# A change to a kernel

A Trainium2 kernel in raw Bass. Each change is traced through the code before it is run; then its result is given, and at the end why.

## The inputs

From the reference program:

~~~python
kernel_name = 'mk_seq_postln_d1_jaxref_r8_af33ec'
_drawn_inputs = setup_inputs
def setup_inputs(seed: int=0):
    np.random.seed(seed)
    _w = jnp.asarray
    def _L0_attn_setup():
        import jax, jax.numpy as jnp
        import numpy as np
        B, S, D = (4, 512, 128)
        key = jax.random.key(seed)
        ks = jax.random.split(key, 7)
        scale = 1.0 / np.sqrt(D)
        return {'x': jax.random.normal(ks[0], (B, S, D), dtype=jnp.float32), 'W_in': jax.random.normal(ks[1], (D, D), dtype=jnp.float32) * scale, 'W_select': jax.random.normal(ks[2], (D, D), dtype=jnp.float32) * scale, 'W_gate': jax.random.normal(ks[3], (D, D), dtype=jnp.float32) * scale, 'W_out': jax.random.normal(ks[4], (D, D), dtype=jnp.float32) * scale, 'W_delta': jax.random.normal(ks[5], (D, D), dtype=jnp.float32) * scale, 'log_a': jax.random.normal(ks[6], (D,), dtype=jnp.float32) * 0.1}
    _L0_attn_in = _L0_attn_setup()
    def _L0_ffn_setup():
        import jax, jax.numpy as jnp
        import numpy as np
        TOPK = 8
        BN_EPS = 1e-05
        key = jax.random.key(seed)
        ks = jax.random.split(key, 5)
        b, n, d = (2, 128, 128)
        h, nk, kd = (8, 32, 128)
        ne = nk * nk
        scale = 0.02
        return {'inputs': jax.random.normal(ks[0], (b, n, d), jnp.float32), 'gamma': jnp.ones((d,), jnp.float32), 'beta': jnp.zeros((d,), jnp.float32), 'w_q': jax.random.normal(ks[1], (2 * h * kd, d), jnp.float32) * scale, 'keys': jax.random.normal(ks[2], (h, nk, 2, kd), jnp.float32) * scale, 'key_in': jax.random.normal(ks[3], (ne, d), jnp.float32) * scale, 'key_out': jax.random.normal(ks[4], (ne, d), jnp.float32) * scale}
    _L0_ffn_in = _L0_ffn_setup()
    _d = {'L0_attn_x': _L0_attn_in['x'], 'L0_attn_W_in': _L0_attn_in['W_in'], 'L0_attn_W_select': _L0_attn_in['W_select'], 'L0_attn_W_gate': _L0_attn_in['W_gate'], 'L0_attn_W_out': _L0_attn_in['W_out'], 'L0_attn_W_delta': _L0_attn_in['W_delta'], 'L0_attn_log_a': _L0_attn_in['log_a'], 'L0_ffn_gamma': _L0_ffn_in['gamma'], 'L0_ffn_beta': _L0_ffn_in['beta'], 'L0_ffn_w_q': _L0_ffn_in['w_q'], 'L0_ffn_keys': _L0_ffn_in['keys'], 'L0_ffn_key_in': _L0_ffn_in['key_in'], 'L0_ffn_key_out': _L0_ffn_in['key_out']}
    _x0 = _d['L0_attn_x']
    _d['L0_attn_x'] = jax.random.normal(jax.random.fold_in(jax.random.key(seed), 1), (4, 1024, 128), dtype=_x0.dtype)
    del _x0
    return _d
def setup_inputs(seed=0):
    import zlib
    import numpy as np
    out = dict(_drawn_inputs(seed))
    spreads = {'L0_ffn_gamma': (1.0, 0.6), 'L0_ffn_beta': (0.0, 0.8)}
    factors = {'L0_attn_log_a': 7.388,
     'L0_ffn_w_q': 8.0,
     'L0_ffn_keys': 8.0,
     'L0_ffn_key_in': 8.0,
     'L0_ffn_key_out': 8.0}
    for name, (base, spread) in spreads.items():
        noise = np.random.default_rng([zlib.crc32(name.encode()), seed]).standard_normal(out[name].shape)
        drawn = base * np.exp(spread * noise) if base else spread * noise
        out[name] = jnp.asarray(drawn.astype(out[name].dtype))
    for name, factor in factors.items():
        out[name] = (out[name] * factor).astype(out[name].dtype)
    return out
~~~

## The kernel

This version passes the check below. Parts that the changes do not touch are left out, as marked.

~~~python
from contextlib import ExitStack
import concourse.bass as bass
from concourse import mybir
ALU = mybir.AluOpType
ACT = mybir.ActivationFunctionType
AX_X = mybir.AxisListType.X
F32 = mybir.dt.float32
F16 = mybir.dt.float16
U16 = mybir.dt.uint16
U32 = mybir.dt.uint32
I32 = mybir.dt.int32
P = 128
LN_EPS = 1e-5
BN_EPS = 1e-5
W_SCALE = 2.0 ** 14
RANK = 4096.0
CODE_BASE = 128
EXP_CAP = 40.0
LAG = 2
def seqffn_kernel(nc, x, w_in, w_select, w_gate, w_out, w_delta, log_a, gamma, beta, w_q, keys,
                  key_in, key_out, out):
    B, S, D = x.shape
    H, NK, _, KD = keys.shape
    NE = NK * NK
    TOPK = 8
    T = B * S // P
    CH = 4
    CW = CH * P
    NCH = T // CH
    RING = 4
    ROW_CH = S // CW
    ROWS = 2 * H
    RH = 2 * H
    NCAND = 20
    SL = H * TOPK
    NS = T // 2
    SW = 2 * P
    NI, NJ = 64, 16
    GL = 6
    GELU_STEP = (0,) + tuple(range(1, NS - 2, 2))
    JR = NJ // 2
    assert D == P and KD == P and NK == 32 and H == 8 and NE == NI * NJ
    x_v = x.rearrange("b (n p e) d -> p (b n) e d", p=P, e=2)
    out_v = out.rearrange("b (n p e) d -> p (b n) e d", p=P, e=2)
    with ExitStack() as ctx:
        def sb(name, shape, dt=F32):
            return ctx.enter_context(nc.sbuf_tensor(name, shape, dt))
        def sem(name):
            return ctx.enter_context(nc.semaphore(name))
        psum = ctx.enter_context(nc.psum_tensor("psum", [P, 8 * 512], F32))
        def bank(i):
            return psum[:, i * 512:(i + 1) * 512]
# ... lines 53 to 66 left out
        WIDE = NCH * CW
# ... lines 68 to 103 left out
        XW, YW = P * NI // 2, P * NJ // 2
# ... lines 105 to 108 left out
        AW = NJ * P
        at_pn = XW + 3 * YW
        pn = arena[:, at_pn:at_pn + 3 * AW].rearrange("p (u j w) -> p u j w", u=3, j=NJ)
        at_gl = at_pn + 3 * AW
        gl = arena[:, at_gl:at_gl + GL * AW].rearrange("p (u j w) -> p u j w", u=GL, j=NJ)
        zf = nat[:, 0:CH, :]
        st2 = sb("st2", [P, CH, 6])
# ... lines 116 to 136 left out
        names = """iota_done ld_w ld_wout ld_keys ld_experts ld_rest ld_x0 ld_x1 ld_x2 ld_x3 ld_x4 ld_x5 ld_x6 ld_x7 c_ident c_iota
# ... lines 138 to 141 left out
            xn_done sim_mm sims_ready vals_done idx_done ixf_done cand_done top_done dif_done ex_done
            lo_done code_done dt_done sgn_done hi_done hi_copied picked_done exk_done codes_done z_done zinv_done
            wk_done whi_done wlo_done conv_done lists_mm lists_evac hoty_done hot_done
            p_mm p_evac g_mm gelu_done a_done a_tail y2_mm zf_done st2_done mv2_done sd2 rstd2_done nmr2_done
            out_done stored""".split()
        s = {n: sem(n) for n in names}
        def p_base(m, hf):
            return 0 if m * 2 + hf in (2 * NS - 3, 2 * NS - 1) else b_p
        W_GROUPS = ((0, 4), (4, 5), (5, 9), (9, 13), (13, 17))
        block = ctx.enter_context(nc.Block())
        def wait(eng, name, value):
            if value <= 0:
                return
            eng.wait_ge(s[name], value)
        def by_parity(cols):
            return cols.rearrange("d (m p e) -> d m e p", p=P, e=2)
        @block.sync
        def _(sp_eng):
            for c in range(NCH):
                sp_eng.dma_start(x1[:, c * CH:(c + 1) * CH, :].rearrange("p (m e) d -> p m e d", e=2),
                                 x_v[:, 2 * c:2 * c + 2]).then_inc(s[f"ld_x{c}"], 16)
                if c == 0:
                    for n, w in enumerate((w_delta, w_in, w_select, w_gate)):
                        sp_eng.dma_start(nat[:, n, :], w).then_inc(s["ld_w"], 16)
            for g in range(2):
                sp_eng.dma_start(nat[:, 5 + 2 * g:7 + 2 * g, :],
                                 keys[4 * g:4 * g + 4].rearrange("h k p d -> (h k) p d")).then_inc(s["ld_keys"], 16)
            sp_eng.dma_start(wq[:, :, :], w_q.rearrange("(r k) d -> k r d", k=P)).then_inc(s["ld_keys"], 16)
            for b in range(2):
                half = slice(64 * b, 64 * b + 64)
                sp_eng.dma_start(nat[half, 9:17, :],
                                 key_in.rearrange("(i c b) d -> b i c d", c=JR, b=2)[b]).then_inc(s["ld_experts"], 16)
                sp_eng.dma_start(ko[half, :, :],
                                 key_out.rearrange("(i j) d -> i j d", j=NJ)).then_inc(s["ld_experts"], 16)
            out_q = outb.rearrange("p (m e) d -> p m e d", e=2)
            for q in range(NCH - 1):
                wait(sp_eng, "out_done", q + 1)
                sp_eng.dma_start(out_v[:, 2 * q:2 * q + 2], out_q).then_inc(s["stored"], 16)
            for u in range(2):
                sp_eng.wait_ge(s["out_done"], NCH + u)
                sp_eng.dma_start(out_v[:, NS - 2 + u], out_q[:, u]).then_inc(s["stored"], 16)
            sp_eng.wait_ge(s["stored"], 16 * (NCH + 1))
        @block.gpsimd
        def _(pool):
# ... lines 186 to 194 left out
            def update(c):
                k = c % RING
                wait(pool, "sel_done", c + 1)
                wait(pool, "tin_done", c + 1)
                pool.tensor_tensor(tin[:, k], sel[:, k], tin[:, k], ALU.mult).then_inc(s["upd_done"], 1)
            for c in range(NCH):
                update(c)
            pool.wait_ge(s["rstd1_done"], 1)
            for c in (6, 7):
                for n in range(c * CH, (c + 1) * CH):
                    end = pool.tensor_scalar(x1[:, n, :], x1[:, n, :], mv1[:, n:n + 1, 0], rstd1[:, n:n + 1],
                                             ALU.subtract, ALU.mult)
                end.then_inc(s["nrm_pool"], 1)
            def candidate_sums(m):
                wait(pool, "vals_done", m * 2 + 2)
                wait(pool, "top_done", m)
                wait(pool, "dt_done", m)
                vx, vy = vals[:, 0], vals[:, 1]
                pool.tensor_tensor(cand[:, :, 0:8], vx[:, :, 0:1].to_broadcast([P, RH, 8]), vy, ALU.add)
                pool.tensor_tensor(cand[:, :, 8:12], vx[:, :, 1:2].to_broadcast([P, RH, 4]), vy[:, :, 0:4], ALU.add)
                pool.tensor_tensor(cand[:, :, 12:16].rearrange("p h (a b) -> p h a b", a=2),
                                   vx[:, :, 2:4].unsqueeze(3).to_broadcast([P, RH, 2, 2]),
                                   vy[:, :, 0:2].unsqueeze(2).to_broadcast([P, RH, 2, 2]), ALU.add)
                pool.tensor_tensor(cand[:, :, 16:20], vx[:, :, 4:8], vy[:, :, 0:1].to_broadcast([P, RH, 4]),
                                   ALU.add).then_inc(s["cand_done"], 1)
                wait(pool, "cand_done", m + 1)
                wait(pool, "ex_done", m)
                pool.tensor_tensor(dif[:, :, :], cand[:, :, :], cand[:, :, 0:1].to_broadcast([P, RH, NCAND]),
                                   ALU.subtract).then_inc(s["dif_done"], 1)
            def candidate_codes(m):
                wait(pool, "idx_done", m * 2 + 2)
                pool.tensor_copy(iyf[:, :, :], idx[:, 1])
                pool.tensor_scalar(ixf[:, :, :], idx[:, 0], float(CODE_BASE), float(NK), ALU.add, ALU.mult).then_inc(
                    s["ixf_done"], 1)
                wait(pool, "ixf_done", m + 1)
                wait(pool, "hi_done", m)
                iy = iyf[:, :, :]
                pool.tensor_tensor(code[:, :, 0:8], ixf[:, :, 0:1].to_broadcast([P, RH, 8]), iy, ALU.add)
                pool.tensor_tensor(code[:, :, 8:12], ixf[:, :, 1:2].to_broadcast([P, RH, 4]), iy[:, :, 0:4], ALU.add)
                pool.tensor_tensor(code[:, :, 12:16].rearrange("p h (a b) -> p h a b", a=2),
                                   ixf[:, :, 2:4].unsqueeze(3).to_broadcast([P, RH, 2, 2]),
                                   iy[:, :, 0:2].unsqueeze(2).to_broadcast([P, RH, 2, 2]), ALU.add)
                pool.tensor_tensor(code[:, :, 16:20], ixf[:, :, 4:8], iy[:, :, 0:1].to_broadcast([P, RH, 4]),
                                   ALU.add).then_inc(s["code_done"], 1)
            def over_eighth(m):
                wait(pool, "top_done", m + 1)
                wait(pool, "sgn_done", m)
                pool.tensor_tensor(above[:, :, :], cand[:, :, :], top[:, :, 7:8].to_broadcast([P, RH, NCAND]),
                                   ALU.subtract).then_inc(s["dt_done"], 1)
            def halves(m):
                wait(pool, "lists_mm", m)
                wait(pool, "wk_done", m + 1)
                flat = wk[:, :, :].rearrange("p h k -> p (h k)")
                pool.tensor_copy(lists[:, 2, :], flat).then_inc(s["whi_done"], 1)
                wait(pool, "whi_done", m + 1)
                pool.tensor_tensor(lists[:, 3, :], flat, lists[:, 2, :], ALU.subtract).then_inc(s["wlo_done"], 1)
            def weigh(m):
                wait(pool, "p_evac", m * 2 + 2)
                wait(pool, "gelu_done", (m // 2 + 1) * JR)
                for r in range(4):
                    js = slice(4 * r, 4 * r + 4)
                    pool.tensor_tensor(gl[:, m % GL, js], pn[:, m % 3, js], gl[:, m % GL, js],
                                       ALU.mult).then_inc(s["a_done"], 1)
            for m in range(NS + 1):
                if m < NS:
                    candidate_sums(m)
                if m == NS:
                    weigh(NS - 3)
                if m >= 1:
                    halves(m - 1)
                if 3 <= m < NS:
                    weigh(m - 3)
                if m == NS:
                    weigh(NS - 2)
                if m < NS:
                    candidate_codes(m)
                    over_eighth(m)
        @block.scalar
        def _(act):
            act.dma_start(cols[:, 0:1], log_a.rearrange("(d o) -> d o", o=1)).then_inc(s["ld_rest"], 16)
            act.dma_start(cols[:, 1:2], gamma.rearrange("(d o) -> d o", o=1)).then_inc(s["ld_rest"], 16)
            act.dma_start(cols[:, 2:3], beta.rearrange("(d o) -> d o", o=1)).then_inc(s["ld_rest"], 16)
            act.dma_start(nat[:, 4, :], w_out).then_inc(s["ld_wout"], 16)
            def weights_out(g):
                lo, hi = W_GROUPS[g]
                act.wait_ge(s["w_trn"], g + 1)
                act.activation(trn[:, lo:hi, :], b_w[g][:, 0:(hi - lo) * P], ACT.Copy,
                               scale=0.25 if g == 1 else 1.0).then_inc(s["w_evac"], 1)
            act.wait_ge(s["ld_rest"], 48)
            act.activation(a_base[:, :], cols[:, 0:1], ACT.Sigmoid).then_inc(s["c_cols"], 1)
            act.wait_ge(s["c_cols"], 1)
            act.mul(neg_a[:, :], a_base[:, :], -1.0).then_inc(s["c_nega"], 1)
            weights_out(0)
            weights_out(1)
            for c in range(NCH + 1):
                if c < NCH:
                    wait(act, "z_delta", c + 1)
                    act.activation(zd[:, c], b_delta[c % 2], ACT.Copy).then_inc(s["z_out"], 1)
                if c >= 1:
                    wait(act, "zc_done", c)
                    act.activation(ln1[:, c - 1], ln1[:, c - 1], ACT.Exp).then_inc(s["e_done"], 1)
# ... lines 296 to 325 left out
            def norm_here(c):
                act.wait_ge(s["nmr1_done"], 1)
                for n in range(c * CH, (c + 1) * CH):
                    end = act.activation(x1[:, n, :], x1[:, n, :], ACT.Identity, bias=nmr1[:, n:n + 1],
                                         scale=rstd1[:, n:n + 1])
                end.then_inc(s["nrm_act"], 1)
# ... lines 332 to 340 left out
            def normed(m):
                wait(act, "sim_mm", m * 2)
                act.activation(xn[:, :, :].rearrange("d t (g e) -> d t g e", e=2),
                               x1T[:, m * SW:(m + 1) * SW].rearrange("d (e t g) -> d t g e", e=2, t=2),
                               ACT.Identity, bias=bsc[:, 1:2], scale=bsc[:, 0:1]).then_inc(s["xn_done"], 1)
            def sims_out(m):
                for t in range(2):
                    wait(act, "sim_mm", m * 2 + (t + 1))
                    wait(act, "idx_done", m * 2 - 3 + t)
                    act.activation(sims[:, m % 2, t].rearrange("p r k -> p (r k)"), b_sim[t], ACT.Copy).then_inc(
                        s["sims_ready"], 1)
            def exps(m):
                wait(act, "dif_done", m + 1)
                wait(act, "lo_done", m)
                act.activation(ex[:, :], dif[:, :, :].rearrange("p h c -> p (h c)"), ACT.Exp).then_inc(s["ex_done"], 1)
            def low_halves(m):
                wait(act, "ex_done", m + 1)
                wait(act, "picked_done", m)
                act.activation(words16[:, :, :, 0], ex16, ACT.Copy).then_inc(s["lo_done"], 1)
            def high_copied(m):
                wait(act, "hi_done", m + 1)
                wait(act, "picked_done", m)
                act.activation(words16[:, 1, :, 1], words16[:, 0, :, 1], ACT.Copy).then_inc(s["hi_copied"], 1)
            def signs(m):
                wait(act, "dt_done", m + 1)
                wait(act, "hi_done", m)
                act.activation(sgn[:, :], above[:, :, :].rearrange("p h c -> p (h c)"), ACT.Sign).then_inc(s["sgn_done"], 1)
            def convert(m):
                wait(act, "codes_done", m + 1)
                wait(act, "lists_mm", m)
                act.activation(lists[:, 0:2, :], codes[:, :, :], ACT.Copy).then_inc(s["conv_done"], 1)
            def lists_out(m):
                wait(act, "lists_mm", m + 1)
                wait(act, "hot_done", m * 2)
                act.activation(listsT[:, :, :, :].rearrange("p h f t -> p f h t"),
                               b_lists.rearrange("p (f h t) -> p f h t", f=4, h=2), ACT.Copy).then_inc(s["lists_evac"], 1)
            def p_out(m, hf):
                wait(act, "p_mm", m * 2 + hf + 1)
                if hf == 0:
                    wait(act, "a_done", (m - 2) * 4)
                src = psum[:, p_base(m, hf) * 512:(p_base(m, hf) + 2) * 512].rearrange("p (t g j) -> p j t g", t=2, j=NJ)
                dst = pn[:, m % 3].rearrange("p j (t g) -> p j t g", t=2)[:, :, :, 32 * hf:32 * hf + 32]
                act.activation(dst, src, ACT.Copy, scale=1.0 / W_SCALE).then_inc(s["p_evac"], 1)
            def gelus(q):
                wait(act, "y2_mm", q * 2 - 4)
                for r in range(JR):
                    if r == 2:
                        signs(GELU_STEP[q])
                    wait(act, "g_mm", q * JR + (r + 1))
                    act.activation(gl[:, (2 * q) % GL:(2 * q) % GL + 2, 2 * r:2 * r + 2, :].rearrange("p m j w -> p j m w"),
                                   b_g[r % 2].rearrange("p (j m w) -> p j m w", j=2, m=2), ACT.Gelu).then_inc(
                                       s["gelu_done"], 1)
            def spread2(q):
                wait(act, "mv2_done", q + 1)
                wait(act, "nmr2_done", q)
                wait(act, "out_done", q)
                act.activation(rstd2[:, :], mv2[:, :, 1], ACT.Sqrt, bias=eps[:, 0:1]).then_inc(s["sd2"], 1)
            def norm_out(q):
                wait(act, "nmr2_done", q + 1)
                wait(act, "stored", q * 16)
                for t in range(CH):
                    end = act.activation(outb[:, t, :], zf[:, t, :], ACT.Identity, bias=nmr2[:, t:t + 1],
                                         scale=rstd2[:, t:t + 1])
                end.then_inc(s["out_done"], 1)
            def spread2_half(u):
                n = slice(2 * u, 2 * u + 2)
                act.wait_ge(s["mv2_done"], NCH + u)
                act.wait_ge(s["out_done"], NCH - 1)
                act.activation(rstd2[:, n], mv2[:, n, 1], ACT.Sqrt, bias=eps[:, 0:1]).then_inc(s["sd2"], 1)
            def norm_out_half(u):
                act.wait_ge(s["nmr2_done"], NCH + u)
                act.wait_ge(s["stored"], 16 * (NCH - 1))
                for t in range(2 * u, 2 * u + 2):
                    end = act.activation(outb[:, t, :], zf[:, t, :], ACT.Identity, bias=nmr2[:, t:t + 1],
                                         scale=rstd2[:, t:t + 1])
                end.then_inc(s["out_done"], 1)
            normed(0)
            sims_out(0)
            normed(1)
            for m in range(NS + 1):
                if m >= 1:
                    high_copied(m - 1)
                if m >= 2:
                    p_out(m - 2, 0)
                if m < NS:
                    exps(m)
                if m >= 1:
                    convert(m - 1)
                if m < NS:
                    low_halves(m)
                if m >= 1:
                    lists_out(m - 1)
                if m >= 2:
                    p_out(m - 2, 1)
                if m + 1 < NS:
                    sims_out(m + 1)
                if m + 2 < NS:
                    normed(m + 2)
                if m in GELU_STEP:
                    gelus(GELU_STEP.index(m))
                if m >= 5 and m % 2:
                    spread2(m // 2 - 2)
                if m < NS and m not in GELU_STEP:
                    signs(m)
                if m >= 6 and m % 2 == 0:
                    norm_out(m // 2 - 3)
            spread2(NCH - 2)
            p_out(NS - 1, 0)
            p_out(NS - 1, 1)
            norm_out(NCH - 2)
            for u in range(2):
                spread2_half(u)
                norm_out_half(u)
        @block.vector
        def _(dve):
            dve.wait_ge(s["c_iota"], 1)
            dve.tensor_copy(iota[:, :, :], iota_i[:, :, :]).then_inc(s["iota_done"], 1)
            def evac_x(c):
                wait(dve, "xT_mm", c + 1)
                dve.tensor_copy(by_parity(xT[:, c]), b_xT[c % 2].rearrange("d (m e p) -> d m e p", m=2, e=2)).then_inc(
                    s["xT_evac"], 1)
            def capped(c):
                wait(dve, "z_out", c + 1)
                dve.tensor_scalar(ln1[:, c], zd[:, c], EXP_CAP, None, ALU.min).then_inc(s["zc_done"], 1)
            def softplus(c):
                wait(dve, "ln_done", c + 1)
                dve.scalar_tensor_tensor(out=zd[:, c], in0=ln1[:, c], scalar=1e-4, in1=zd[:, c], op0=ALU.max,
                                         op1=ALU.max).then_inc(s["sp_done"], 1)
            def scan(c):
                k = c % RING
                wait(dve, "upd_done", c + 1)
                wait(dve, "decay_done", c + 1)
                wait(dve, "scan_done", c)
                dve.tensor_tensor_scan(states[:, k], b_decay, tin[:, k],
                                       0.0 if c % ROW_CH == 0 else states[:, k - 1, CW - 1:CW],
                                       ALU.mult, ALU.add).then_inc(s["scan_done"], 1)
            def gate_out(c):
                k = c % RING
                wait(dve, "gate_done", c + 1)
                wait(dve, "scan_done", c + 1)
                wait(dve, "y1_mm", c + 1 - RING)
                dve.scalar_tensor_tensor(out=outg[:, k], in0=gate[:, k], scalar=1.0, in1=states[:, k], op0=ALU.add,
                                         op1=ALU.mult).then_inc(s["gated"], 1)
            def add_y(c):
                wait(dve, "y1_mm", c + 1)
                mine = x1[:, c * CH:(c + 1) * CH, :]
                dve.tensor_tensor(mine, b_y1[c % 2].rearrange("p (t d) -> p t d", t=CH), mine, ALU.add).then_inc(s["x1_sum"], 1)
                wait(dve, "x1_sum", c + 1)
                for t in range(CH):
                    dve.bn_stats(st1[:, c * CH + t, :], x1[:, c * CH + t, :]).then_inc(s["st1_done"], 1)
# ... lines 491 to 507 left out
            dve.wait_ge(s["mv1_done"], 3)
            dve.tensor_scalar(mv1[:, :, 0], mv1[:, :, 0], 0.5, None, ALU.mult).then_inc(s["mv1_done"], 1)
            dve.scalar_tensor_tensor(out=mv1[:, :, 1], in0=mv1[:, :, 1], scalar=0.25, in1=mv1[:, :, 1],
                                     op0=ALU.mult, op1=ALU.mult).then_inc(s["mv1_done"], 1)
            dve.wait_ge(s["mv1_done"], 5)
            dve.scalar_tensor_tensor(out=mv1[:, :, 1], in0=rstd1[:, :], scalar=1.0 / D, in1=mv1[:, :, 1],
                                     op0=ALU.mult, op1=ALU.add).then_inc(s["mv1_done"], 1)
            dve.wait_ge(s["sd1"], 1)
            dve.reciprocal(rstd1[:, :], rstd1[:, :]).then_inc(s["rstd1_done"], 1)
            dve.wait_ge(s["rstd1_done"], 1)
            dve.scalar_tensor_tensor(out=nmr1[:, :], in0=mv1[:, :, 0], scalar=-1.0, in1=rstd1[:, :],
                                     op0=ALU.mult, op1=ALU.mult).then_inc(s["nmr1_done"], 1)
            def norm_x1(c):
                for n in range(c * CH, (c + 1) * CH):
                    end = dve.tensor_scalar(x1[:, n, :], x1[:, n, :], mv1[:, n:n + 1, 0], rstd1[:, n:n + 1],
                                            ALU.subtract, ALU.mult)
                end.then_inc(s["nrm"], 1)
            def batch_stats(c):
                wait(dve, "x1T_evac", c + 1)
                dve.bn_stats(bst[:, c, :], b_x1T[c % RING]).then_inc(s["bst_done"], 1)
# ... lines 528 to 532 left out
            batch_stats(2)
            norm_x1(5)
            for c in range(3, NCH):
                batch_stats(c)
            dve.wait_ge(s["bst_done"], NCH)
            dve.bn_aggr(bmv[:, :], bst[:, :, :]).then_inc(s["bmv_done"], 1)
            dve.wait_ge(s["bsd_done"], 1)
            dve.reciprocal(bsd[:, :], bsd[:, :]).then_inc(s["bsd_inv"], 1)
            dve.wait_ge(s["bsd_inv"], 1)
            dve.tensor_tensor(bsc[:, 0:1], bsd[:, :], cols[:, 1:2], ALU.mult).then_inc(s["bsc_half"], 1)
            dve.wait_ge(s["bsc_half"], 1)
            dve.tensor_tensor(bsd[:, :], bsc[:, 0:1], bmv[:, 0:1], ALU.mult).then_inc(s["bsc_mu"], 1)
            dve.wait_ge(s["bsc_mu"], 1)
            dve.tensor_tensor(bsc[:, 1:2], cols[:, 2:3], bsd[:, :], ALU.subtract).then_inc(s["bsc_done"], 1)
            def greatest(m):
                for t in range(2):
                    wait(dve, "sims_ready", m * 2 + (t + 1))
                    wait(dve, "idx_done", m * 2 - 1 + t)
                    for r in range(ROWS):
                        p, h = r // H, r % H
                        end = dve.max(vals[:, p, t * H + h, :], sims[:, m % 2, t, r, :])
                    end.then_inc(s["vals_done"], 1)
            def indices(m):
                for t in range(2):
                    wait(dve, "vals_done", m * 2 + (t + 1))
                    for r in range(ROWS):
                        p, h = r // H, r % H
                        end = dve.max_index(idx[:, p, t * H + h, :], vals[:, p, t * H + h, :], sims[:, m % 2, t, r, :])
                    end.then_inc(s["idx_done"], 1)
            def top_sums(m):
                wait(dve, "cand_done", m + 1)
                for r in range(RH):
                    end = dve.max(top[:, r, :], cand[:, r, :])
                end.then_inc(s["top_done"], 1)
            def pack(m):
                wait(dve, "code_done", m + 1)
                wait(dve, "sgn_done", m + 1)
                wait(dve, "picked_done", m)
                dve.scalar_tensor_tensor(
                    out=words16[:, 0, :, 1], in0=sgn[:, :], scalar=RANK,
                    in1=code[:, :, :].rearrange("p h c -> p (h c)"),
                    op0=ALU.mult, op1=ALU.add).then_inc(s["hi_done"], 1)
            def pick(m):
                wait(dve, "lo_done", m + 1)
                wait(dve, "hi_done", m + 1)
                for w in range(2):
                    if w == 1:
                        wait(dve, "hi_copied", m + 1)
                    for r in range(RH):
                        end = dve.max(picked[:, w, r, :], words[:, w, r, :])
                end.then_inc(s["picked_done"], 1)
            def weights_and_codes(m):
                wait(dve, "conv_done", m)
                wait(dve, "picked_done", m + 1)
                dve.tensor_copy(exk16, picked16[:, :, :, 0]).then_inc(s["exk_done"], 1)
                dve.tensor_scalar(codes[:, 0, :], picked16[:, 0, :, 1], NE - NJ, None, ALU.bitwise_and)
                wait(dve, "exk_done", m + 1)
                dve.reduce_sum(zsum[:, :], exk[:, :, :], AX_X).then_inc(s["z_done"], 1)
                dve.tensor_scalar(codes[:, 1, :], picked16[:, 0, :, 1], NJ - 1, None,
                                  ALU.bitwise_and).then_inc(s["codes_done"], 1)
                wait(dve, "z_done", m + 1)
                dve.reciprocal(zinv[:, :], zsum[:, :]).then_inc(s["zinv_done"], 1)
                wait(dve, "zinv_done", m + 1)
                wait(dve, "wlo_done", m)
                dve.scalar_tensor_tensor(out=wk[:, :, :], in0=exk[:, :, :], scalar=W_SCALE,
                                         in1=zinv[:, :].unsqueeze(2).to_broadcast([P, RH, TOPK]), op0=ALU.mult,
                                         op1=ALU.mult).then_inc(s["wk_done"], 1)
            def hots_of(m, hf):
                at = slice(32 * hf, 32 * hf + 32)
                def spread(f, n):
                    v = listsT[:, hf, f, :].rearrange("p (g s) -> p g s", s=2)
                    return v.unsqueeze(2).to_broadcast([P, 32, n, 2])
                wait(dve, "lists_evac", m + 1)
                dve.tensor_tensor(hoty[:, at], iota[:, NI:].unsqueeze(1).to_broadcast([P, 32, NJ, 2]),
                                  spread(1, NJ), ALU.is_equal).then_inc(s["hoty_done"], 1)
                wait(dve, "p_mm", m * 2 - 1 + hf)
                dve.tensor_tensor(hotx[:, at], iota[:, 0:NI].unsqueeze(1).to_broadcast([P, 32, NI, 2]),
                                  spread(0, NI), ALU.is_equal)
                wait(dve, "hoty_done", m * 2 + hf + 1)
                both = listsT[:, hf, 2:4, :].rearrange("p w (g s) -> p (w g) s", s=2).unsqueeze(2)
                dve.tensor_tensor(hotw[:, :, at].rearrange("p w g j s -> p w (g j s)"),
                                  hoty[:, at].rearrange("p g j s -> p (g j s)").unsqueeze(1).to_broadcast(
                                      [P, 2, 32 * NJ * 2]),
                                  both.to_broadcast([P, 64, NJ, 2]), ALU.mult).then_inc(s["hot_done"], 1)
            def residual(q):
                wait(dve, "out_done", q)
                wait(dve, "y2_mm", q * 2 + 2)
                dve.tensor_tensor(zf.rearrange("p (m e) d -> p m e d", e=2), y2.rearrange("p e m d -> p m e d"),
                                  x1[:, q * CH:(q + 1) * CH, :].rearrange("p (m e) d -> p m e d", e=2),
                                  ALU.add).then_inc(s["zf_done"], 1)
                wait(dve, "zf_done", q + 1)
                for t in range(CH):
                    end = dve.bn_stats(st2[:, t, :], zf[:, t, :])
                end.then_inc(s["st2_done"], 1)
                wait(dve, "st2_done", q + 1)
                for t in range(CH):
                    end = dve.bn_aggr(mv2[:, t, :], st2[:, t, :])
                end.then_inc(s["mv2_done"], 1)
            def scales(q):
                wait(dve, "sd2", q + 1)
                dve.reciprocal(rstd2[:, :], rstd2[:, :]).then_inc(s["rstd2_done"], 1)
                wait(dve, "rstd2_done", q + 1)
                dve.scalar_tensor_tensor(out=nmr2[:, :], in0=mv2[:, :, 0], scalar=-1.0, in1=rstd2[:, :],
                                         op0=ALU.mult, op1=ALU.mult).then_inc(s["nmr2_done"], 1)
            for m in range(NS + 1):
                if m < NS:
                    greatest(m)
                if m >= 1:
                    pack(m - 1)
                    pick(m - 1)
                    weights_and_codes(m - 1)
                if m < NS:
                    indices(m)
                    top_sums(m)
                if m >= 1:
                    hots_of(m - 1, 0)
                    if m >= 5 and m % 2:
                        residual(m // 2 - 2)
                    if m >= 6 and m % 2 == 0:
                        scales(m // 2 - 3)
                    hots_of(m - 1, 1)
            def last_residual(u):
                n = slice(2 * u, 2 * u + 2)
                dve.wait_ge(s["out_done"], NCH - 1)
                dve.wait_ge(s["y2_mm"], NS - 1 + u)
                dve.tensor_tensor(zf[:, n, :], y2[:, :, 0] if u == 0 else y_last, x1[:, T - 4 + 2 * u:T - 2 + 2 * u, :],
                                  ALU.add).then_inc(s["zf_done"], 1)
                dve.wait_ge(s["zf_done"], NCH + u)
                for t in range(2 * u, 2 * u + 2):
                    end = dve.bn_stats(st2[:, t, :], zf[:, t, :])
                end.then_inc(s["st2_done"], 1)
                dve.wait_ge(s["st2_done"], NCH + u)
                for t in range(2 * u, 2 * u + 2):
                    end = dve.bn_aggr(mv2[:, t, :], st2[:, t, :])
                end.then_inc(s["mv2_done"], 1)
            def last_scales(u):
                n = slice(2 * u, 2 * u + 2)
                dve.wait_ge(s["sd2"], NCH + u)
                dve.reciprocal(rstd2[:, n], rstd2[:, n]).then_inc(s["rstd2_done"], 1)
                dve.wait_ge(s["rstd2_done"], NCH + u)
                dve.scalar_tensor_tensor(out=nmr2[:, n], in0=mv2[:, n, 0], scalar=-1.0, in1=rstd2[:, n],
                                         op0=ALU.mult, op1=ALU.mult).then_inc(s["nmr2_done"], 1)
            residual(NCH - 2)
            dve.wait_ge(s["gelu_done"], NCH * JR)
            for hf in range(2):
                if hf == 1:
                    scales(NCH - 2)
                dve.wait_ge(s["p_evac"], (NS - 1) * 2 + hf + 1)
                at = slice(32 * hf, 32 * hf + 32)
                a = gl[:, (NS - 1) % GL].rearrange("p j (t g) -> p j t g", t=2)[:, :, :, at]
                dve.tensor_tensor(a, pn[:, (NS - 1) % 3].rearrange("p j (t g) -> p j t g", t=2)[:, :, :, at], a,
                                  ALU.mult).then_inc(s["a_tail"], 1)
            for u in range(2):
                last_residual(u)
                last_scales(u)
        @block.tensor
        def _(pe):
            def weights(g):
                lo, hi = W_GROUPS[g]
                for n in range(lo, hi):
                    end = pe.transpose(b_w[g][:, (n - lo) * P:(n - lo + 1) * P], nat[:, n, :], ident[:, :])
                end.then_inc(s["w_trn"], 1)
            def turn_x(c):
                wait(pe, f"ld_x{c}", 16)
                wait(pe, "xT_evac", c - 1)
                for t in range(CH):
                    end = pe.transpose(b_xT[c % 2][:, t * P:(t + 1) * P], x1[:, c * CH + t, :], ident[:, :])
                end.then_inc(s["xT_mm"], 1)
            def project_delta(c):
                wait(pe, "xT_evac", c + 1)
                wait(pe, "z_out", c - 1)
                pe.matmul(b_delta[c % 2], trn[:, 0, :], xT[:, c], start=True, stop=True).then_inc(s["z_delta"], 1)
            def project(c, which=(2, 1, 3)):
                for n in which:
                    to, done, used = {2: (b_sel, "z_sel", "sel_tanh"), 1: (b_in, "z_in", "tin_done"),
                                      3: (b_gate, "z_gate", "gate_done")}[n]
                    wait(pe, used, c if n == 3 else c - 1)
                    pe.matmul(to[c % 2], trn[:, n, :], xT[:, c], start=True, stop=True).then_inc(s[done], 1)
            def project_out(c):
                wait(pe, "gated", c + 1)
                wait(pe, "x1_sum", c - 1)
                for t in range(CH):
                    end = pe.matmul(b_y1[c % 2][:, t * P:(t + 1) * P], by_parity(outg[:, c % RING])[:, t // 2, t % 2],
                                    trn[:, 4, :], start=True, stop=True)
                end.then_inc(s["y1_mm"], 1)
# ... lines 718 to 751 left out
            for g in range(3, 5):
                weights(g)
            for c in range(NCH):
                if c in (1, 3):
                    wait(pe, "nrm_act", c // 2 + 1)
                elif c in (6, 7):
                    wait(pe, "nrm_pool", c - 5)
                else:
                    wait(pe, "nrm", (1, 0, 2, 0, 3, 4)[c])
                wait(pe, "bst_done", c + 1 - RING)
                for t in range(CH):
                    end = pe.transpose(b_x1T[c % RING][:, t * P:(t + 1) * P], x1[:, c * CH + t, :], ident[:, :])
                end.then_inc(s["x1T_mm"], 1)
            pe.wait_ge(s["x1T_evac"], NCH)
            def scores(m):
                wait(pe, "xn_done", m + 1)
                for t in range(2):
                    wait(pe, "sims_ready", m * 2 - 1 + t)
                    pe.matmul(b_sim[t], xn[:, t], msim[:, :], start=True, stop=True).then_inc(s["sim_mm"], 1)
            def lists_turned(m):
                wait(pe, "conv_done", m + 1)
                wait(pe, "wlo_done", m + 1)
                wait(pe, "lists_evac", m)
                for f in range(4):
                    end = pe.transpose(b_lists[:, f * P:(f + 1) * P], lists[:, f, :], ident16[:, :])
                end.then_inc(s["lists_mm"], 1)
            def scatter(m, hf, first=0, last=32):
                if p_base(m, hf) != b_p:
                    pe.wait_ge(s["sims_ready"], 2 * NS)
                wait(pe, "p_evac", m * 2 + hf - (1 if m * 2 + hf > 2 * NS - 4 else 0))
                wait(pe, "hot_done", m * 2 + (hf + 1))
                for k in range(first, last):
                    g = 32 * hf + k
                    for e in range(2):
                        for tile in range(2):
                            rows = slice(64 * tile, 64 * tile + 64)
                            at = (p_base(m, hf) + tile) * 512 + NJ * k
                            for part in range(2):
                                end = pe.matmul(psum[64 * e:64 * e + 64, at:at + NJ], hotx[rows, g, :, e],
                                                hotw[rows, part, g, :, e], start=(part == 0), stop=(part == 1))
                if last == 32:
                    end.then_inc(s["p_mm"], 1)
            def experts_in(q):
                tokens = x1T[:, q * CW:(q + 1) * CW].rearrange("d (m e p) -> d e m p", m=2, e=2)
                for r in range(JR):
                    wait(pe, "gelu_done", q * JR + r - 1)
                    for b in range(2):
                        for e in range(2):
                            end = pe.matmul(b_g[r % 2][64 * e:64 * e + 64, b * SW:(b + 1) * SW],
                                            trn[:, 9 + r, 64 * b:64 * b + 64], tokens[:, e], start=True, stop=True)
                    end.then_inc(s["g_mm"], 1)
            def experts_out(m):
                wait(pe, "zf_done", m // 2)
                for j in range(NJ):
                    if m < NS - 1:
                        wait(pe, "a_done", m * 4 + j // 4 + 1)
                    else:
                        pe.wait_ge(s["a_tail"], 2)
                    for e in range(2):
                        rows = slice(64 * e, 64 * e + 64)
                        end = pe.matmul(y2[:, e, m % 2] if m < NS - 1 else y_last[:, e], gl[rows, m % GL, j, :], ko[rows, j, :], start=(j == 0),
                                        stop=(j == NJ - 1))
                end.then_inc(s["y2_mm"], 1)
            scores(0)
            for m in range(NS + 1):
                if m >= 2:
                    scatter(m - 2, 1, 0, 12)
                if m >= 1:
                    lists_turned(m - 1)
                if m >= 2:
                    scatter(m - 2, 1, 12, 32)
                if m + 1 < NS:
                    scores(m + 1)
                if m in GELU_STEP:
                    experts_in(GELU_STEP.index(m))
                if m == NS:
                    wait(pe, "lists_evac", m)
                    experts_out(m - 3)
                if m >= 1:
                    scatter(m - 1, 0)
                if 3 <= m < NS:
                    wait(pe, "lists_evac", m)
                    experts_out(m - 3)
            scatter(NS - 1, 1)
            experts_out(NS - 2)
            experts_out(NS - 1)
_INS = ['L0_attn_x', 'L0_attn_W_in', 'L0_attn_W_select', 'L0_attn_W_gate', 'L0_attn_W_out', 'L0_attn_W_delta',
        'L0_attn_log_a', 'L0_ffn_gamma', 'L0_ffn_beta', 'L0_ffn_w_q', 'L0_ffn_keys', 'L0_ffn_key_in',
        'L0_ffn_key_out']
def kernel(**inputs):
    import numpy as _np
    import concourse.bacc as _bacc
    from concourse import mybir as _mybir
    from concourse.bass_utils import run_bass_kernel_spmd as _run
    nc = _bacc.Bacc("TRN2", target_bir_lowering=False, num_devices=1)
    arrays, args = {}, []
    for name in _INS:
        a = _np.ascontiguousarray(inputs[name])
        arrays[f"in_{name}_dram"] = a
        args.append(nc.dram_tensor(f"in_{name}_dram", a.shape, _mybir.dt.from_np(a.dtype), kind="ExternalInput").ap())
    shape = inputs['L0_attn_x'].shape
    args.append(nc.dram_tensor("out_0_dram", shape, _mybir.dt.float32, kind="ExternalOutput").ap())
    seqffn_kernel(nc, *args)
    r = _run(nc, [arrays], core_ids=[0])
    return r.results[0]["out_0_dram"]
~~~

## The check

Each version is built for the chip and then run in the instruction-level simulator with its race detector on. The run must end, and the outputs must be finite and agree with the reference within bounds. A version can fail by a data race, a semaphore race, a deadlock, NaN or inf, wrong values, a read of memory that it has not written, or a refusal by the build. The simulator fills memory that was never written with NaN and refuses most reads of bytes that still belong to an earlier tile. The race detector takes semaphore waits and drains, with what follows from them, as order. Queue order serves between TensorE's matmuls and transposes, except in the row-tile case below; on another engine it does not order a compute instruction's write after an earlier compute instruction's read, whatever the distance. It also counts as data races, when nothing orders them, two engines on one PSUM bank and 32-partition quadrant, reads included; two matmuls from different row tiles of one tiling mode into one bank and quadrant; and two Pool instructions in which different Q7 cores both read or both write the same 16 partitions, the cores being counted from each operand's start partition. A wait on an engine's compute instruction covers its earlier compute instructions. Most reads of SBUF or PSUM bytes last written under another tensor's name are refused, padding included.

## Change 1, to the kernel above

~~~diff
--- before.py
+++ after.py
@@ -248,27 +248,28 @@
                 pool.tensor_copy(lists[:, 2, :], flat).then_inc(s["whi_done"], 1)
                 wait(pool, "whi_done", m + 1)
                 pool.tensor_tensor(lists[:, 3, :], flat, lists[:, 2, :], ALU.subtract).then_inc(s["wlo_done"], 1)
-            def weigh(m):
-                wait(pool, "p_evac", m * 2 + 2)
+            def weigh(m, hf):
+                wait(pool, "p_evac", m * 2 + hf + 1)
                 wait(pool, "gelu_done", (m // 2 + 1) * JR)
-                for r in range(4):
-                    js = slice(4 * r, 4 * r + 4)
-                    pool.tensor_tensor(gl[:, m % GL, js], pn[:, m % 3, js], gl[:, m % GL, js],
-                                       ALU.mult).then_inc(s["a_done"], 1)
-            for m in range(NS + 1):
+                at = slice(32 * hf, 32 * hf + 32)
+                values = gl[:, m % GL].rearrange("p j (t g) -> p j t g", t=2)[:, :, :, at]
+                p = pn[:, m % 3].rearrange("p j (t g) -> p j t g", t=2)[:, :, :, at]
+                for r in range(2):
+                    js = slice(JR * r, JR * r + JR)
+                    pool.tensor_tensor(values[:, js], p[:, js], values[:, js], ALU.mult).then_inc(s["a_done"], 1)
+            for m in range(NS + 2):
+                if m >= 2:
+                    halves(m - 2)
+                if m >= 4:
+                    weigh(m - 4, 1)
                 if m < NS:
                     candidate_sums(m)
-                if m == NS:
-                    weigh(NS - 3)
-                if m >= 1:
-                    halves(m - 1)
-                if 3 <= m < NS:
-                    weigh(m - 3)
-                if m == NS:
-                    weigh(NS - 2)
+                if m >= 3:
+                    weigh(m - 3, 0)
                 if m < NS:
                     candidate_codes(m)
                     over_eighth(m)
+            weigh(NS - 2, 1)
         @block.scalar
         def _(act):
             act.dma_start(cols[:, 0:1], log_a.rearrange("(d o) -> d o", o=1)).then_inc(s["ld_rest"], 16)
@@ -417,32 +418,32 @@
             normed(0)
             sims_out(0)
             normed(1)
-            for m in range(NS + 1):
-                if m >= 1:
-                    high_copied(m - 1)
+            for m in range(NS + 2):
+                if m >= 3:
+                    p_out(m - 3, 0)
                 if m >= 2:
-                    p_out(m - 2, 0)
+                    lists_out(m - 2)
                 if m < NS:
                     exps(m)
-                if m >= 1:
-                    convert(m - 1)
-                if m < NS:
-                    low_halves(m)
-                if m >= 1:
-                    lists_out(m - 1)
-                if m >= 2:
-                    p_out(m - 2, 1)
                 if m + 1 < NS:
                     sims_out(m + 1)
                 if m + 2 < NS:
                     normed(m + 2)
+                if 1 <= m <= NS:
+                    high_copied(m - 1)
+                if m >= 3:
+                    p_out(m - 3, 1)
+                if m < NS:
+                    low_halves(m)
+                if 1 <= m <= NS:
+                    convert(m - 1)
                 if m in GELU_STEP:
                     gelus(GELU_STEP.index(m))
-                if m >= 5 and m % 2:
+                elif m < NS:
+                    signs(m)
+                if 5 <= m < NS and m % 2:
                     spread2(m // 2 - 2)
-                if m < NS and m not in GELU_STEP:
-                    signs(m)
-                if m >= 6 and m % 2 == 0:
+                if 6 <= m <= NS and m % 2 == 0:
                     norm_out(m // 2 - 3)
             spread2(NCH - 2)
             p_out(NS - 1, 0)
@@ -553,6 +554,7 @@
                         end = dve.max(vals[:, p, t * H + h, :], sims[:, m % 2, t, r, :])
                     end.then_inc(s["vals_done"], 1)
             def indices(m):
+                wait(dve, "code_done", m)
                 for t in range(2):
                     wait(dve, "vals_done", m * 2 + (t + 1))
                     for r in range(ROWS):
@@ -560,6 +562,7 @@
                         end = dve.max_index(idx[:, p, t * H + h, :], vals[:, p, t * H + h, :], sims[:, m % 2, t, r, :])
                     end.then_inc(s["idx_done"], 1)
             def top_sums(m):
+                wait(dve, "dt_done", m)
                 wait(dve, "cand_done", m + 1)
                 for r in range(RH):
                     end = dve.max(top[:, r, :], cand[:, r, :])
@@ -634,23 +637,22 @@
                 wait(dve, "rstd2_done", q + 1)
                 dve.scalar_tensor_tensor(out=nmr2[:, :], in0=mv2[:, :, 0], scalar=-1.0, in1=rstd2[:, :],
                                          op0=ALU.mult, op1=ALU.mult).then_inc(s["nmr2_done"], 1)
-            for m in range(NS + 1):
+            for m in range(NS + 2):
                 if m < NS:
                     greatest(m)
-                if m >= 1:
+                    indices(m)
+                    top_sums(m)
+                if 1 <= m <= NS:
                     pack(m - 1)
                     pick(m - 1)
                     weights_and_codes(m - 1)
-                if m < NS:
-                    indices(m)
-                    top_sums(m)
-                if m >= 1:
-                    hots_of(m - 1, 0)
-                    if m >= 5 and m % 2:
+                if m >= 2:
+                    hots_of(m - 2, 0)
+                    if 5 <= m < NS and m % 2:
                         residual(m // 2 - 2)
-                    if m >= 6 and m % 2 == 0:
+                    if 6 <= m <= NS and m % 2 == 0:
                         scales(m // 2 - 3)
-                    hots_of(m - 1, 1)
+                    hots_of(m - 2, 1)
             def last_residual(u):
                 n = slice(2 * u, 2 * u + 2)
                 dve.wait_ge(s["out_done"], NCH - 1)
@@ -772,15 +774,16 @@
                 wait(pe, "conv_done", m + 1)
                 wait(pe, "wlo_done", m + 1)
                 wait(pe, "lists_evac", m)
+                wait(pe, "zf_done", m // 2 - 1)
                 for f in range(4):
                     end = pe.transpose(b_lists[:, f * P:(f + 1) * P], lists[:, f, :], ident16[:, :])
                 end.then_inc(s["lists_mm"], 1)
-            def scatter(m, hf, first=0, last=32):
+            def scatter(m, hf):
                 if p_base(m, hf) != b_p:
                     pe.wait_ge(s["sims_ready"], 2 * NS)
                 wait(pe, "p_evac", m * 2 + hf - (1 if m * 2 + hf > 2 * NS - 4 else 0))
                 wait(pe, "hot_done", m * 2 + (hf + 1))
-                for k in range(first, last):
+                for k in range(32):
                     g = 32 * hf + k
                     for e in range(2):
                         for tile in range(2):
@@ -789,8 +792,7 @@
                             for part in range(2):
                                 end = pe.matmul(psum[64 * e:64 * e + 64, at:at + NJ], hotx[rows, g, :, e],
                                                 hotw[rows, part, g, :, e], start=(part == 0), stop=(part == 1))
-                if last == 32:
-                    end.then_inc(s["p_mm"], 1)
+                end.then_inc(s["p_mm"], 1)
             def experts_in(q):
                 tokens = x1T[:, q * CW:(q + 1) * CW].rearrange("d (m e p) -> d e m p", m=2, e=2)
                 for r in range(JR):
@@ -804,7 +806,7 @@
                 wait(pe, "zf_done", m // 2)
                 for j in range(NJ):
                     if m < NS - 1:
-                        wait(pe, "a_done", m * 4 + j // 4 + 1)
+                        wait(pe, "a_done", m * 4 + 3 + j // JR)
                     else:
                         pe.wait_ge(s["a_tail"], 2)
                     for e in range(2):
@@ -813,25 +815,20 @@
                                         stop=(j == NJ - 1))
                 end.then_inc(s["y2_mm"], 1)
             scores(0)
-            for m in range(NS + 1):
+            for m in range(NS + 2):
                 if m >= 2:
-                    scatter(m - 2, 1, 0, 12)
-                if m >= 1:
-                    lists_turned(m - 1)
-                if m >= 2:
-                    scatter(m - 2, 1, 12, 32)
+                    lists_turned(m - 2)
                 if m + 1 < NS:
                     scores(m + 1)
+                if m >= 3:
+                    scatter(m - 3, 1)
+                if m >= 4:
+                    wait(pe, "lists_evac", m - 1)
+                    experts_out(m - 4)
                 if m in GELU_STEP:
                     experts_in(GELU_STEP.index(m))
-                if m == NS:
-                    wait(pe, "lists_evac", m)
-                    experts_out(m - 3)
-                if m >= 1:
-                    scatter(m - 1, 0)
-                if 3 <= m < NS:
-                    wait(pe, "lists_evac", m)
-                    experts_out(m - 3)
+                if m >= 2:
+                    scatter(m - 2, 0)
             scatter(NS - 1, 1)
             experts_out(NS - 2)
             experts_out(NS - 1)
~~~

### Trace

1. The hunks, in order.
 - Pool: `weigh(m, hf)` halves by `g` columns (gl, pn, a_done, p_evac). The loop is `NS + 2`, with `halves(m-2)`, `weigh(m-4, 1)` and `weigh(m-3, 0)`, then `weigh(NS-2, 1)`.
 - Act: `p_out` and `lists_out` are one trip later; `high_copied`, `low_halves` and `convert` are reordered (pn, b_lists, listsT, words16, lists).
 - DVE: `indices` gains `code_done >= m` and `top_sums` gains `dt_done >= m`; both now precede `pack(m-1)`. `hots_of` is one trip later.
 - PE: `lists_turned` gains a `zf_done` wait, `scatter` is whole, the a_done threshold in `experts_out` changes, and the loop is reordered.

2. Constants: T = 32, NCH = 8, NS = 16, so trips run 0..17. GELU_STEP = (0,1,3,5,7,9,11,13).

3. a_done counts. Pool issues weigh(0,0) at trip 3, weigh(0,1) then weigh(1,0) at trip 4, up to weigh(13,1) and weigh(14,0) at trip 17, then weigh(14,1). Each adds 2. For m, hf 0 gives 4m+1 and 4m+2; hf 1 gives 4m+3 and 4m+4. `experts_out` waits `m * 4 + 3 + j // JR`: 4m+3 for j 0..7 (both hf 0 pieces and the first hf 1 piece), and 4m+4 for j 8..15. At m = 14 the last is 60 = 15*4. Exact.

4. Does each weigh half read what was evacuated? `p_out` writes `[:, :, :, 32 * hf:32 * hf + 32]` of `(t g)`, the slice weigh takes. p_evac `m*2+hf+1` is that half. For pn reuse, `p_out(m, 0)` waits a_done `(m-2)*4`, the end of weigh(m-3,1), the former holder of slot m%3. The views are at most 4-D, in SBUF, on partition 0, so the cores match.

5. gl reuse. gelus(q) waits y2_mm 2q-4, so experts_out(2q-5) is finished. At q = 7 (trip 13) slots 2 and 3 were held by m = 8 and 9; count 10 covers both. PE reaches experts_out(9) at trip 13 before `experts_in`, so no cycle arises there.

6. DVE moves `indices(m)` before `pack(m-1)`. Does idx get overwritten while Pool reads it? `pack` used to supply code_done m; now `wait(dve, "code_done", m)` does. For top, read by `over_eighth(m-1)`, dt_done m covers it. vals: `greatest(m)` waits idx_done, and `top_sums(m-1)` already waited cand_done m, covering Pool's reads. iyf and ixf: Pool rewrites them after idx_done 2m+2, which follows DVE's code_done m, which follows the old Pool readers. That chain closes the write after read on Pool too.

7. `picked` is the less visible case. `pick(m-1)` overwrites what `weights_and_codes(m-2)` read on the same engine. Formerly `hots_of(m-2)` sat between them and waited lists_evac, hence codes_done; now it does not. Inside `weights_and_codes`, `wait(dve, "zinv_done", m + 1)` waits on a reciprocal issued after both codes instructions and the exk copy. It covers every read of picked. exk and zinv are read by the wk instruction, and the next rewrite follows the picked_done wait of a later DVE instruction. Closed.

8. words16, ex, sgn and code. `low_halves(m)` waits picked_done m; `high_copied(m-1)` waits hi_done m and picked_done m-1. `pack` waits picked_done m-1, and that pick had waited hi_copied, so the Act read is covered. `exps(m)` waits lo_done m, `signs(m)` hi_done m, `candidate_codes(m)` hi_done m.

9. hoty, hotx, hotw, listsT. `hots_of(k)` waits lists_evac k+1, and `lists_out(k)` waited hot_done 2k, so hoty's earlier readers are done. hotx and hotw wait p_mm 2k-1+hf, exactly scatter(k-1,hf). `lists`: `convert(k)` and `halves(k)` both wait lists_mm k. `wk` waits wlo_done.

10. PSUM: do b_lists, y2 and its reader share a bank? The bank assignments are left out. Since experts_out writes y2 from two row tiles, its two e parts need different banks, so b_lists may well share one. Take the sharing as true and test.
 - DVE residual(q) at trip 2q+5 waits y2_mm 2q+2, issued after lists_turned(2q+3). The next, lists_turned(2q+4), waits zf_done (2q+4)//2 - 1 = q+1, so residual(q)'s read is over.
 - Act lists_out(2q+3): PE waits `lists_evac` m-1 = 2q+4 before experts_out(2q+1), so that read ends before residual. lists_out(2q+4) follows lists_turned(2q+4).
 - experts_out(m-4) follows lists_evac m-1, and no transposes intervene before it. At trip 17 the value is 16, every list; the tail needs no more.
 - The last threshold, m = 15: 15//2-1 = 6; residual(5) at DVE trip 15 supplies the sixth. Reachable.
 The sharing is safe.

11. Scatter banks. Indices 29 and 31 use base 0, and wait sims_ready 32. Index 30 waits p_evac 29, index 28's evacuation from b_p; index 31 waits 30, index 29's. `p_out(14,0)` at Act trip 17 gives 29 before PE needs it. Losing the split into 12 and 20 removes `first` and `last`; each call now increments p_mm once.

12. Deadlock, middle trip m = 9.
 - PE: lists_turned(7) needs conv_done 8 (Act trip 8) and wlo_done 8 (halves(7), first on Pool trip 9, with wk_done 8 from DVE trip 8). scores(10) needs normed(10) from trip 8. scatter(6,1) needs hot_done 14 (DVE trip 8) and p_evac 13 from p_out(6,0), first on Act trip 9, whose scatter(6,0) ended PE trip 8. experts_out(5) needs lists_evac 8 from lists_out(7), second on Act, and a_done 24 from weigh(5,1), on p_evac 12 (Act trip 8). scatter(7,0) needs hots_of(7,0) and p_evac 14.
 - Act: exps(9) needs Pool sums(9), on greatest(9). sims_out(10) needs idx_done 18. high_copied(8) needs pack(8), after indices(9) and top_sums(9); these need code_done 9 and dt_done 9 (Pool trip 8) and cand_done 10. p_out(6,1) needs only scatter(6,1). low_halves(9) follows pick(8), whose hi_copied is already issued. convert(8) needs lists_mm 8 and codes_done 9. gelus(5) follows experts_in(5), and its signs(9) needs over_eighth(9).
 - Pool: weigh(6,0) needs p_out(6,0); codes(9) needs idx_done 20 and hi_done 9.
 - DVE: weights_and_codes(8) needs wlo_done 8. hots_of(7,0) needs p_mm 13. residual(2) needs y2_mm 6, experts_out(5). hots_of(7,1) needs p_mm 14, scatter(6,1).
 No cycle.

13. First trips: at m = 0 all new waits are zero or negative and skip; at 2 lists_turned(0) has wlo_done 1 from halves(0). weigh(0,0) at 3 needs gelu_done 8, from trip 0.

14. Last trips. At 16, Pool weigh(12,1) and weigh(13,0); DVE pick(15) has lo_done 16; scales(5) has sd2 6. At 17, hots_of(15,0) needs p_mm 29 and hots_of(15,1) p_mm 30, both from scatters PE issues first. experts_out(13) needs a_done 56, from weigh(13,1) with p_evac 28. residual(6) needs y2_mm 14, and out_done 6 from norm_out(5) at Act 16. spread2(6) then precedes p_out(15,0), which needs a_done 52. scatter(15,1) needs p_evac 30. weigh(14,1) needs p_evac 30. signs(15) comes through `elif m < NS`. Every count is met.

15. Weighing. No fault follows from the printed lines. The riskiest new access is lists_turned writing b_lists beside DVE's read of y2, closed by `wait(pe, "zf_done", m // 2 - 1)`. The next is picked's rewrite, closed by the zinv_done wait. Left-out bank assignments leave a small doubt. The version is expected to pass.

Verdict before the run: it passes the check (chance of passing: 88 in 100).

### Result

The version passed the check. It also gave the right result on a Trainium2 chip.

## Why change 1 passed

A near version failed with a data race:

~~~text
PsumBankConflict: PSUM bank conflict (core 0): PE WRITE(psum) and the earlier DVE READ(psum) both use PSUM bank 7, partitions 0-31, and nothing orders them: the earlier instruction is DVE instruction #815 and engine PE is only synchronized with DVE instructions through #814.
Prior Instruction I-2627 : DVE TensorTensor wait:S[y2_mm]>=2 out=[dt.float32@nat_set:[[2176, 128], [1, 512]]] in=[dt.float32@psum_set+3328:[[4096, 128], [128, 2], [512, 2], [1, 128]], dt.float32@x1_set:[[4096, 128], [1, 512]]] op=AluOpType.add  update:S[zf_done]++1
[cut]
~~~

From that version to this one:

~~~diff
--- before.py
+++ after.py
@@ -775,4 +775,5 @@
                 wait(pe, "wlo_done", m + 1)
                 wait(pe, "lists_evac", m)
+                wait(pe, "zf_done", m // 2 - 1)
                 for f in range(4):
                     end = pe.transpose(b_lists[:, f * P:(f + 1) * P], lists[:, f, :], ident16[:, :])
~~~

The riskiest place is PSUM bank 7. The near version's message shows `residual(0)`, the DVE TensorTensor waiting `y2_mm` >= 2, reading from psum+3328 with step 512 and count 2. That is columns 256 to 511 of banks 6 and 7. The unnamed PE write is likely `lists_turned(4)` into `b_lists`.

PE had met DVE last through `hot_done` 7, from `hots_of(3, 0)`. `residual(0)` comes next, which fits "#815" against "through #814". The lines `conv_done`, `wlo_done` and `lists_evac` do not order that read.

The added `wait(pe, "zf_done", m // 2 - 1)` gives 1 at m = 4, so the read has ended. It is reachable, since `residual(0)` needs only `y2_mm` 2, issued one PE trip earlier.

Before change 1, `scatter(m - 2, 1, 0, 12)` stood before `lists_turned(m - 1)`. Its `hot_done` wait covered `hots_of(4, 1)`, issued after `residual(0)`.

The deciding rule, two engines on one bank and quadrant unordered, is in the check and the message. The Trainium skill's PSUM page makes it a chip hazard for reads too. The near version on a chip: not run.

The trace in hindsight. Step 10 decided it: it tested `b_lists` against `y2` and found `zf_done` q+1 before `lists_turned(2q+4)`. Recounted: at m = 15 the threshold is 15//2 - 1 = 6, met by `residual(5)`; a_done at m = 14 ends at 60; `scatter` index 30 waits p_evac 29. Step 10 rested on left-out bank assignments and took the sharing as true; the near version's message confirms that `y2` reaches bank 7 and that an unordered PE write shares it. Steps 7 and 12 also stand: the `zinv_done` wait covers the reads of `picked`, and the run found no cycle. That settles the doubt left in step 15 for the simulator, and the separate chip run gave the right result.

To carry over. When software-pipelined stages are reordered, list for each PSUM bank shared by two buffers which wait on the writer's queue covered the other engine's last read, and check that one still stands before the moved write.
